# A change to a kernel

A Trainium2 kernel in raw Bass. Each change is traced through the code before it is run; then its result is given, and at the end why.

## The inputs

From the reference program:

~~~python
kernel_name = 'mk_xattn_ffn_d2_seqx_r8_d462a8'
~~~

The reference program's inputs, by name, type and shape:

~~~text
x: float32 [16, 128, 128]
ctx_1024: float32 [16, 128, 128]
L0_xattn_WQ: float32 [128, 128]
L0_xattn_WK: float32 [128, 128]
L0_xattn_WV: float32 [128, 128]
L0_xattn_WO: float32 [128, 128]
L0_xattn_bO: float32 [128]
L0_ffn_rw1: float32 [128, 128]
L0_ffn_rb1: float32 [128]
L0_ffn_rw2: float32 [128, 8]
L0_ffn_rb2: float32 [8]
L0_ffn_ew1: float32 [8, 128, 256]
L0_ffn_eb1: float32 [8, 256]
L0_ffn_ew2: float32 [8, 256, 128]
L0_ffn_eb2: float32 [8, 128]
L1_xattn_Wq: float32 [128, 128]
L1_xattn_bq: float32 [128]
L1_xattn_Wk: float32 [128, 128]
L1_xattn_bk: float32 [128]
L1_xattn_Wv: float32 [128, 128]
L1_xattn_bv: float32 [128]
L1_xattn_Wo: float32 [128, 128]
L1_xattn_bo: float32 [128]
L1_ffn_sim_matrix: float32 [128, 16]
L1_ffn_gates: float32 [16]
L1_ffn_q_proj: float32 [16, 128, 128]
L1_ffn_k_proj: float32 [16, 128, 128]
L1_ffn_v_proj: float32 [16, 128, 128]
L1_ffn_o_proj: float32 [16, 128, 128]
~~~

## The kernel

This version passes the check below. Parts that the changes do not touch are left out, as marked.

~~~python
import concourse.bass as bass
from concourse import mybir
from contextlib import ExitStack
import numpy as np
F32, F32R, BF16, U32 = mybir.dt.float32, mybir.dt.float32r, mybir.dt.bfloat16, mybir.dt.uint32
ALU = mybir.AluOpType
ACT = mybir.ActivationFunctionType
AX = mybir.AxisListType
B, S, D = 16, 128, 128
H, HD = 16, 8
KD = 4
QUADS, PER = 4, 4
# ... lines 13 to 15 left out
HC = H0 // 128
E1 = 16
G, GT = 4, 4
GW = GT * S
# ... lines 20 to 23 left out
def r2(ap):
    return ap.bitcast(F32)
class Core:
    def __init__(self, nc, ctx):
        self.nc, self.ctx, self.phases = nc, ctx, 0
        self.bank = [ctx.enter_context(nc.psum_tensor(f"bank{i}", [128, 512], F32)) for i in range(8)]
        self.rooms, self.ew_place, self.proj_place = ExitStack(), ExitStack(), ExitStack()
        self.x = self.sb("x_res", [128, B, D])
    def sb(self, name, shape, dt=F32):
        return self.ctx.enter_context(self.nc.sbuf_tensor(name, shape, dt))
# ... lines 34 to 36 left out
    def at(self, stack, name, shape, dt=F32):
        return stack.enter_context(self.nc.sbuf_tensor(f"{name}_{self.phases}", shape, dt))
# ... lines 39 to 49 left out
def chain(eng, sem):
    count = [0]
    def link(ins):
        count[0] += 1
        ins.then_inc(sem, 1)
        eng.wait_ge(sem, count[0])
    return link
PASSED = []
def stand(eng, sem, value):
    eng.wait_ge(sem, value)
    eng.sem_inc(PASSED[-1], 1)
def setup(nc, k, a):
    sb, sem = k.sb, k.sem
# ... lines 63 to 65 left out
    k.mask1 = sb("mask1", [128, S])
    k.mask_qk = sb("mask_qk", [128, PER, S], BF16)
    k.ones = sb("ones", [128, 128])
    k.iota = sb("iota", [128, E1])
# ... lines 70 to 75 stand in the diff
    loads = [(k.x[:], a["x"]), (k.ident[:], a["c_ident"]), (k.mask1[:], a["c_mask"]),
             (k.iota[:], a["c_iota"]), (k.rope[:], a["c_rope"])]
    for n in range(2):
        k.wq.append(sb(f"wq{n}", [128, 128]))
# ... lines 80 to 82 left out
    k.bq = sb("bq", [128, 128])
    k.bkv = sb("bkv", [128, 256])
    k.sim = sb("sim", [128, E1])
    k.gates = sb("gates", [128, E1])
# ... lines 87 to 96 left out
    k.sig = sb("sig", [128, E1])
# ... lines 98 to 119 left out
    s_load, s_pool, s_c, s_z = sem("setup_load"), sem("setup_pool"), sem("setup_dve"), sem("zeroed")
    with nc.Block() as block:
        @block.sync
        def _(sp):
            for dst, src in loads:
                sp.dma_start(dst, src).then_inc(s_load, 16)
            sp.wait_ge(s_load, 16 * len(loads))
            for group, done in zip(later, k.weights_in):
                for dst, src in group:
                    sp.dma_start(dst, src).then_inc(done, 16)
        @block.gpsimd
        def _(pool):
# ... lines 132 to 141 stand in the diff
            dve.tensor_copy(k.mask_qk[:], k.mask1[:].unsqueeze(1).broadcast_to([128, PER, S])).then_inc(s_c, 1)
            dve.wait_ge(s_c, 3)
def zero_pads(pool, k, done):
    for n in range(2):
        pool.memset(r2(k.kpad[n][:]), 0.0).then_inc(done, 1)
        pool.memset(r2(k.qpad[n][:]), 0.0).then_inc(done, 1)
        pool.memset(k.vaug[n][:], 0.0).then_inc(done, 1)
    pool.wait_ge(done, 6)
    for n in range(2):
# ... lines 151 to 160 stand in the diff
    k.qpad = [sb(f"qpad{n}", [128, H, SLOTS], F32R) for n in range(2)]
    k.kexp = [sb(f"kexp{n}", [128, QUADS, PER, S], F32R) for n in range(2)]
    k.q2exp = [sb(f"q2exp{n}", [128, QUADS, PER, S], F32R) for n in range(2)]
    k.vaug = [sb(f"vaug{n}", [128, H, SLOTS]) for n in range(2)]
    k.ctxc = sb("ctxc", [128, 2, S])
    k.qraw = sb("qraw", [128, 2, D])
    k.kvraw = sb("kvraw", [128, 2, 2 * D])
# ... lines 168 to 184 left out
    sb = k.room()
    k.tn, k.tT = sb("t", [128, B, D]), sb("tT", [128, B, S])
    k.stat16, k.mv16, k.rstd16 = sb("stat16", [128, B, 6]), sb("mv16", [128, B, 2]), sb("rstd16", [128, B])
    k.wT, k.wpad = sb("wT", [128, B * S], F32R), sb("wpad", [128, B, 128], F32R)
    k.lg, k.ex, k.sel, k.tmp, k.best = (sb(s, [128, B, E1]) for s in ("logits", "ex", "chosen", "tmp", "best"))
# ... lines 190 to 192 left out
    k.yT = sb("yT", [128, GW])
# ... lines 194 to 200 left out
        k.th, k.tl = sb("tT_high", [128, B, S], F32R), sb("tT_low", [128, B, S], F32R)
        k.silu = sb("router_silu", [128, G, GW])
def attention(nc, k, a, n):
    rope = n == 1
    if n:
        attention_room(k)
        s_z = k.sem("zeroed_again")
        with nc.Block() as block:
            @block.gpsimd
            def _(pool):
# ... lines 211 to 218 stand in the diff
    (xn_r, kv_r, kvc_r, xt_r, xtc_r, q_r, qc_r, kpad_r, ktr_r, kd_r, qpad_r, qtr_r, q1_r, vaug_r,
     s_r, max_r, slot_r, rez_r, q2tr_r, q2_r, st_r, exp_r, prob_r, pv_r, pvc_r, otr_r, on_r, ot_r, otc_r, op_r,
     res_r, var_r, rstd_r, kspin_r, khi_r, qspin_r, qhi_r, den_r, slot0_r, stat_r, bias_r, bo_r, qbias_r) = map(sem, (
        "xn", "kv", "kv_copied", "xT", "xT_copied", "q", "q_copied", "kpad", "k_turned", "kd",
        "qpad", "q_turned", "q1", "vaug", "scores", "max", "slots", "rezeroed", "q2_turned", "q2",
        "scoresT", "exp", "probs", "pv", "pv_copied", "pv_turned", "o", "oT", "oT_copied", "outproj",
        "residual", "var", "rstd", "k_spun", "k_high", "q_spun", "q_high", "den", "slot0", "stat", "k_bias", "x_bias", "q_bias"))
    kexp_r = [sem(f"kexp{m}") for m in range(2)]
    ctx_in = [sem(f"ctx_in{m}") for m in range(2)]
    q2exp_r = [sem(f"q2exp{m}") for m in range(2)]
    if n:
        prob_r = exp_r
    def early(b, by=2):
        return isinstance(b, int) and b < by
# ... lines 233 to 240 left out
    def isin(b):
        return not isinstance(b, int) or 0 <= b < B
    with nc.Block() as block:
        @block.sync
        def _(sp):
            def load_ctx(b, par):
                if not early(b):
                    stand(sp, kv_r, b - 1)
                sp.dma_start(k.ctxc[:, par, :], ctxT[:, bass.ds(b * S, S)]).then_inc(ctx_in[par], 16)
            def apart(dst, src, done):
                for j in range(PER):
                    rows = slice(SLOTS * j, SLOTS * (j + 1))
                    sp.dma_start(r2(dst[rows, :, j, :]), r2(src[rows, :, :])).then_inc(done, 16)
            def step(b, m):
                par, p, pp = m % 2, b + 1, 1 - m % 2
                if isin(b + 2):
                    load_ctx(b + 2, par)
                if isin(p):
                    stand(sp, kd_r, p + 1)
                    if not early(p):
                        sp.wait_ge(s_r, QUADS * (p - 1))
                    apart(k.kexp[pp], k.kd[(m + 1) % KD], kexp_r[pp])
                if isin(b):
                    stand(sp, q2_r, b + 1)
                    if not early(b):
                        sp.wait_ge(st_r, QUADS * (b - 1))
                    apart(k.q2exp[par], k.q2[par], q2exp_r[par])
            load_ctx(0, 0)
            steps(sp, step)
        @block.gpsimd
        def _(pool):
            def step(b, m):
                par, p, pp, s = m % 2, b + 1, 1 - m % 2, b - 1
                if isin(p + 1):
                    rstd(pool, k, p + 1, par, var_r, rstd_r)
# ... lines 276 to 291 stand in the diff
                    heads = lambda t: t.rearrange("p (h d) -> p h d", d=HD)
                    v = heads(k.kvraw[:, par, D:2 * D])
                    if rope:
                        pool.tensor_tensor(k.vaug[par][:, :, 0:HD], v, heads(k.bkv[:, D:2 * D]), ALU.add).then_inc(vaug_r, 1)
                    else:
# ... lines 297 to 302 stand in the diff
                        pool.affine_select(out=k.pt[q][:], in_=k.pt[q][:], compare_op=ALU.is_ge, fill=0.0, base=0,
                                           pattern=[[0, PER], [1, S]], channel_multiplier=-1).then_inc(prob_r, 1)
            rstd(pool, k, 0, 0, var_r, rstd_r)
            steps(pool, step)
        @block.scalar
        def _(act):
            def exps(s, quads):
                for q in quads:
                    act.wait_ge(st_r, QUADS * s + q + 1)
                    if not early(s, 1):
                        act.wait_ge(pv_r, QUADS * (s - 1) + q + 1)
                    act.activation(k.pt[q][:], ST[q % 2][:], ACT.Exp, scale=SCALE).then_inc(exp_r, 1)
            def step(b, m):
                par, p, pp, s, t = m % 2, b + 1, 1 - m % 2, b - 1, b - 2
                if isin(p):
                    act.wait_ge(kv_r, p + 1)
                    act.wait_ge(xt_r, p + 1)
                    if not early(p):
                        act.wait_ge(kpad_r, 2 * (p - 1))
                        act.wait_ge(vaug_r, p - 1)
                    act.activation(k.kvraw[:, pp, :], IN[:, 0:256], ACT.Copy).then_inc(kvc_r, 1)
                    if not early(p):
                        act.wait_ge(q_r, p - 1)
                    act.activation(k.xnT[:, pp, :], IN[:, 384:512], ACT.Copy).then_inc(xtc_r, 1)
                if isin(t):
                    act.wait_ge(pv_r, QUADS * (t + 1))
                    if not early(t):
                        act.wait_ge(otr_r, t - 1)
                    act.activation(k.pve[:, par, :], PV[:], ACT.Copy).then_inc(pvc_r, 1)
# ... lines 332 to 343 left out
                if isin(t):
# ... lines 345 to 347 left out
                    act.activation(k.ot[:, par, :], IN[:, 0:128], ACT.Copy).then_inc(otc_r, 1)
                if isin(s):
                    exps(s, (2, 3))
                if isin(b):
# ... lines 352 to 354 left out
                    act.activation(k.q2[par][:], TK[:], ACT.Copy).then_inc(q2_r, 1)
                if isin(p):
                    act.wait_ge(qtr_r, p + 1)
                    if not early(p):
                        act.wait_ge(s_r, QUADS * (p - 1))
                    act.activation(k.q1[pp][:], TQ[:], ACT.Copy).then_inc(q1_r, 1)
            steps(act, step)
        @block.vector
        def _(dve):
            def maxima(b, par, quads):
                for q in quads:
                    dve.wait_ge(s_r, QUADS * b + q + 1)
                    dve.tensor_reduce(k.negm[:, par, PER * q:PER * q + PER],
                                      SC[q % 2][:].rearrange("p (h s) -> p h s", s=S), AX.X, ALU.max,
                                      negate=True).then_inc(max_r, 1)
            def step(b, m):
# ... lines 371 to 376 stand in the diff
                    dve.wait_ge(otr_r, t + 1)
                    pv = TQ[:].rearrange("p (h d) -> p h d", d=SLOTS)
                    dve.reciprocal(k.rden[:, par, :], pv[:, :, HD]).then_inc(den_r, 1)
                    dve.wait_ge(den_r, t + 1)
                    if not early(t):
                        dve.wait_ge(ot_r, t - 1)
                    dve.tensor_tensor(k.on[:, par, :].rearrange("p (h d) -> p h d", d=HD), pv[:, :, 0:HD],
                                      k.rden[:, par, :].unsqueeze(2).broadcast_to([128, H, HD]), ALU.mult).then_inc(on_r, 1)
                if isin(b):
                    maxima(b, par, (2, 3))
                    dve.wait_ge(max_r, QUADS * (b + 1))
                    dve.wait_ge(qtr_r, b + 1)
                    slot = k.qpad[par][:, :, NEGMAX:NEGMAX + 2]
                    dve.tensor_copy(slot[:, :, 0], k.negm[:, par, :]).then_inc(slot0_r, 1)
# ... lines 391 to 406 stand in the diff
                    dve.wait_ge(op_r, t + 1)
                    dve.wait_ge(bo_r, t + 1)
                    xt = tile_of(k.x, t)
                    dve.tensor_tensor(xt, IN[:, 128:256], xt, ALU.add).then_inc(res_r, 1)
# ... lines 411 to 413 left out
        def _(pe):
            def step(b, m):
                par, p, pp, s, t = m % 2, b + 1, 1 - m % 2, b - 1, b - 2
                def pass1(quads):
                    for q in quads:
                        if not early(QUADS * b + q):
                            pe.wait_ge(max_r, QUADS * b + q - 1)
# ... lines 421 to 425 left out
                def pass2(quads):
                    for q in quads:
                        if not early(QUADS * s + q):
                            pe.wait_ge(exp_r, QUADS * s + q - 1)
                        pe.matmul(ST[q % 2][:], k.kd[(m - 1) % KD][:, q, :], k.q2exp[pp][:, q, :, :], start=True,
                                  stop=True).then_inc(st_r, 1)
                if isin(p):
                    pe.wait_ge(ctx_in[pp], 8 * (p - pp) + 16)
# ... lines 434 to 475 left out
                if isin(t):
                    pe.wait_ge(on_r, t + 1)
                    if isin(p):
                        pe.wait_ge(qc_r, p + 1)
# ... lines 480 to 494 left out
                if isin(p):
                    pe.wait_ge(qpad_r, 2 * (p + 1))
                    if isin(t):
                        pe.wait_ge(on_r, t + 1)
                    turn(pe, TQ, k.qpad[pp], k.identr, qtr_r)
            steps(pe, step)
def turn(pe, bank, pad, identr, done):
    for q in range(QUADS):
        mm = pe.matmul(bank[:, q * S:q * S + S], pad[:, PER * q:PER * q + PER, :], identr[:], start=True, stop=True)
    mm.then_inc(done, 1)
# ... lines 505 to 514 stand in the diff
    half = HD // 2
    cos = k.rope[:, 0:1, :].broadcast_to([128, H, HD])
    sin = k.rope[:, 1:2, :]
    eng.tensor_tensor(v(t1), v(src), cos, ALU.mult).then_inc(sem, 1)
    eng.tensor_tensor(v(t2)[:, :, 0:half], v(src)[:, :, half:HD], sin[:, :, 0:half].broadcast_to([128, H, half]),
                      ALU.mult).then_inc(sem, 1)
    eng.tensor_tensor(v(t2)[:, :, half:HD], v(src)[:, :, 0:half], sin[:, :, half:HD].broadcast_to([128, H, half]),
                      ALU.mult).then_inc(sem, 1)
    eng.wait_ge(sem, count + 3)
    eng.tensor_tensor(t1, t1, t2, ALU.add).then_inc(sem, 1)
    stand(eng, sem, count + 4)
    return t1
def tile_of(t, b):
    return t[:, b, :] if isinstance(b, int) else t[:, bass.ds(b, 1), :].rearrange("p a d -> p (a d)")
def rstd(pool, k, b, par, var_r, rstd_r):
    stand(pool, var_r, b + 1)
    pool.tensor_scalar(k.rstd[:, par, :], k.mv[:, par, 1:2], EPS, None, ALU.add).then_inc(rstd_r, 1)
# ... lines 532 to 546 left out
def after(eng, sem, value):
    if not (isinstance(value, int) and value <= 0):
        eng.wait_ge(sem, value)
def halves(k, n):
    return list(zip(k.p1[0:3], k.p1h, k.p1l)) if n else [(k.ew1, k.ew1h, k.ew1l), (k.ew2, k.ew2h, k.ew2l)]
def route(nc, k, n):
# ... lines 553 to 555 left out
     for_exp, exped, wpad_r, turned, out_r, high_r, low_r, sel_r, sq_r, n2_r, n2c_r, sn_r, gate_r) = map(sem, (
        "stat", "mv", "rstd", "pool_chain", "dve_chain", "t", "x_plus_t", "tT", "tT_out", "tT_high", "tT_low",
        "router_up", "router_silu", "logits", "row_norm", "wpad_zero", "for_exp", "exped", "wpad", "w_turned", "wT",
        "w_high", "w_low", "selectors", "sim_squared", "sim_norm2", "sim_norm2_out", "sim_normed", "gate_exp"))
    E = E1 if n else E0
    TR, HR, LG = k.bank[0:4], k.bank[4:6], k.bank[6]
    group = lambda t, g: t[:, g * GT:(g + 1) * GT, :]
    flat = lambda t: t.rearrange("p t s -> p (t s)")
# ... lines 564 to 566 left out
    weights = halves(k, n)
    with nc.Block() as block:
        @block.gpsimd
        def _(pool):
            link = chain(pool, pchain_r)
            pool.memset(r2(k.wpad[:]), 0.0).then_inc(pad_r, 1)
            rows = lambda first: k.ident[:, first:first + E].unsqueeze(2).broadcast_to([128, E, 128])
            pool.wait_ge(pad_r, 1)
            SEL = k.sel1 if n else k.sel0
            pool.tensor_tensor(SEL[:], rows(0), rows(E), ALU.add).then_inc(sel_r, 1)
            pool.wait_ge(sel_r, 1)
            pool.wait_ge(mv_r, B)
            var = k.mv16[:, :, 1]
            link(pool.tensor_scalar(k.rstd16[:], var, EPS, None, ALU.add))
            pool.tensor_tensor(k.rstd16[:], k.rstd16[:], k.mhalf[:], ALU.pow).then_inc(rstd_r, 1)
            pool.wait_ge(rstd_r, 1)
            if n:
                r = k.rn[:, 0, :]
                link(pool.tensor_tensor(r, k.rstd16[:], k.rstd16[:], ALU.mult))
                link(pool.tensor_tensor(r, r, var, ALU.mult))
                link(pool.tensor_scalar(r, r, float(D), TINY, ALU.mult, ALU.max))
                pool.tensor_tensor(r, r, k.mhalf[:], ALU.pow).then_inc(rn_r, 1)
                pool.wait_ge(n2c_r, 1)
                link(pool.tensor_tensor(k.nrm[:, 1, :], k.nrm[:, 0, :], k.mhalf[:, 0:E1], ALU.pow))
                pool.tensor_tensor(k.sn[:], k.sim[:], k.nrm[:, 1, :], ALU.mult).then_inc(sn_r, 1)
            for g in range(G):
                if n == 0:
                    pool.wait_ge(t_r, GT * (g + 1))
                    pool.tensor_tensor(group(k.x, g), group(k.x, g), group(k.tn, g), ALU.add).then_inc(kept_r, 1)
# ... lines 596 to 605 stand in the diff
            for b in range(B):
                dve.wait_ge(stat_r, b + 1)
                dve.bn_aggr(k.mv16[:, b, :], k.stat16[:, b, :]).then_inc(mv_r, 1)
            dve.wait_ge(mv_r, B)
            dve.wait_ge(rstd_r, 1)
# ... lines 611 to 621 stand in the diff
                dve.tensor_scalar(k.nrm[:, 0, :], LG[:, 0:E1], TINY, None, ALU.max).then_inc(n2c_r, 1)
                dve.wait_ge(gate_r, 1)
                link(dve.tensor_scalar(k.sig[:], k.sig[:], 1.0, None, ALU.add))
                link(dve.reciprocal(k.sig[:], k.sig[:]))
# ... lines 626 to 637 left out
            for place in range(2):
                at, first = k.top[:, place, :], k.top[:, 2, :]
# ... lines 640 to 656 left out
            dve.tensor_tensor(ex, lg, wide(top), ALU.subtract).then_inc(for_exp, 1)
            dve.wait_ge(exped, 1)
            link(dve.tensor_tensor(ex, ex, sel, ALU.mult))
            link(dve.tensor_reduce(k.rn[:, 1, :], ex, AX.X, ALU.add))
            link(dve.reciprocal(k.rn[:, 1, :], k.rn[:, 1, :]))
            link(dve.tensor_tensor(ex, ex, wide(k.rn[:, 1, :]), ALU.mult))
# ... lines 663 to 689 stand in the diff
        def _(pe):
            def logits(g):
                for t in range(GT):
                    b = g * GT + t
                    rows = k.silu[:, g, t * S:(t + 1) * S] if n == 0 else k.tT[:, b, :]
                    pe.wait_ge(hrc_r if n == 0 else ttc_r, g + 1)
                    if n:
                        pe.wait_ge(sn_r, 1)
                    pe.matmul(LG[:, b * E:(b + 1) * E], rows, k.sn[:] if n else k.rw2[:], start=True, stop=True)\
                      .then_inc(lg_r, 1)
            if n:
                pe.wait_ge(sq_r, 1)
                pe.matmul(LG[:, 0:E1], k.ones[:], k.sq[:], start=True, stop=True).then_inc(n2_r, 1)
            for g in range(G):
                for t in range(GT):
# ... lines 705 to 718 stand in the diff
                pe.wait_ge(th_r, G)
            for g in range(G):
                for t in range(GT):
# ... lines 722 to 728 stand in the diff
    pe.matmul(out, wh, xh, start=first, stop=False)
    pe.matmul(out, wl, xh, start=False, stop=False)
    return pe.matmul(out, wh, xl, start=False, stop=last)
def experts0(nc, k):
    sem = lambda s: k.sem(f"X0_{s}")
    WB, U, Y, T = k.bank[0:2], k.bank[2:4], k.bank[4], k.bank[5]
    wb_r, u_r, silu_r, hw_r, high_r, low_r, down_r, y_r, yc_r, yt_r, res_r = map(sem, (
        "wB", "up", "silu", "weighted", "high", "low", "down", "y", "y_copied", "yT", "residual"))
    N = E0 * HC
    LAG, Z = 4, 4
# ... lines 739 to 743 left out
    with nc.Block() as block:
        def low(eng, v):
            eng.tensor_tensor(k.zl[v % Z][:], k.hw[v % 2][:], r2(k.zh[v % Z][:]), ALU.subtract).then_inc(low_r, 1)
        @block.gpsimd
        def _(pool):
            with pool.Fori(0, G) as g:
                for v in range(N):
                    u = g * N + v
                    pool.wait_ge(high_r, u + 1)
                    low(pool, v)
        @block.vector
        def _(dve):
            def body(g):
                for v in range(N):
                    u = g * N + v
                    if v == LAG + 4 and not (isinstance(g, int) and g == 0):
                        dve.wait_ge(yt_r, g)
                        xg = k.x[:, bass.ds((g - 1) * GT, GT), :]
                        dve.tensor_tensor(xg, T[:].rearrange("p (t d) -> p t d", d=D), xg, ALU.add).then_inc(res_r, 1)
                    if isinstance(g, int) and g == G:
                        continue
                    e, c = v // HC, v % HC
                    if c == 0:
                        after(dve, wb_r, g * E0 + e + 1)
                    after(dve, silu_r, u + 1)
                    after(dve, low_r, u - 1)
                    dve.tensor_tensor(k.hw[c][:], k.hs[c][:], WB[e % 2][:], ALU.mult).then_inc(hw_r, 1)
            groups(dve, body)
        @block.scalar
        def _(act):
            def body(g):
                def high(u, v):
                    if isinstance(g, int) and u < 0:
                        return
                    act.wait_ge(hw_r, u + 1)
                    after(act, down_r, u + 1 - Z)
# ... lines 780 to 785 stand in the diff
                        after(act, hw_r, u - 1)
# ... lines 787 to 795 stand in the diff
            def body(g):
                first, end = isinstance(g, int) and g == 0, isinstance(g, int) and g == G
                def down(v, u):
                    e, c = v // HC, v % HC
                    if v == 0:
                        if not first:
# ... lines 802 to 804 left out
                    three(pe, Y[:], (k.ew2h[:, e, c, :], k.ew2l[:, e, c, :]), (k.zh[v % Z][:], k.zl[v % Z][:]),
                          False, v == N - 1).then_inc(down_r, 1)
                for v in range(N):
                    u = g * N + v
                    e, c = v // HC, v % HC
                    if not end:
# ... lines 811 to 815 left out
                        at = slice(c * 128, (c + 1) * 128)
# ... lines 817 to 819 left out
                    if v < LAG and not first:
                        down(N - LAG + v, u - LAG)
                        if v == LAG - 1:
                            pe.wait_ge(down_r, g * N)
                            pe.sem_inc(y_r, 1)
                    if v >= LAG and not end:
                        down(v - LAG, u - LAG)
                    if v == LAG + 2 and not first:
                        pe.wait_ge(yc_r, g)
# ... lines 829 to 833 left out
def experts1(nc, k, a):
    sem = lambda s: k.sem(f"X1_{s}")
    QKV, WB, A, M, O = k.bank[0:3], k.bank[3:5], k.bank[5], k.bank[6], k.bank[7]
    (wb_r, z_r, high_r, low_r, used_r, qkvc_r, qkv_r, owb_r, oz_r, oused_r, s_r, max_r, nms_r, exp_r, sum_r, p_r,
     pt_r, ptc_r, vn_r, vnc_r, o_r, oc_r, oT_r, oTc_r, out_r, put_r, sent_r) = map(sem, (
        "qkv_wB", "qkv_z", "qkv_high", "qkv_low", "qkv_used", "qkv_copied", "qkv", "o_wB", "o_z", "o_used", "scores",
# ... lines 840 to 846 stand in the diff
            with sp.Fori(0, G) as g:
                stand(sp, put_r, g + 1)
                sp.dma_start(a["out"][:, bass.ds(g * GT, GT), :], k.x[:, bass.ds(g * GT, GT), :]).then_inc(sent_r, 16)
            sp.wait_ge(sent_r, 16 * G)
        @block.gpsimd
        def _(pool):
            with pool.Fori(0, G) as g:
                for e in range(N):
                    pool.wait_ge(high_r, g * N + e + 1)
                    pool.tensor_tensor(k.zl[e % Z][:], k.hw[e % 2][:], r2(k.zh[e % Z][:]), ALU.subtract).then_inc(low_r, 1)
        @block.vector
        def _(dve):
            def add(g):
                dve.wait_ge(out_r, g + 1)
                xg = k.x[:, bass.ds(g * GT, GT), :]
                dve.tensor_tensor(xg, A[:].rearrange("p (t d) -> p t d", d=D), xg, ALU.add).then_inc(put_r, 1)
            def attend(g, stage):
                if stage == 0:
# ... lines 865 to 868 left out
                    dve.tensor_scalar(k.nm4[:, 0:GT], k.nm4[:, 0:GT], SCALE1, None, ALU.mult).then_inc(nms_r, 1)
                if stage == 1:
                    dve.wait_ge(exp_r, GT * (g + 1))
                    dve.reciprocal(k.nm4[:, 2 * GT:3 * GT], k.nm4[:, GT:2 * GT]).then_inc(sum_r, 1)
                    dve.wait_ge(sum_r, g + 1)
                    p3 = k.probs[:].rearrange("p (t s) -> p t s", s=S)
                    dve.tensor_tensor(p3, p3, k.nm4[:, 2 * GT:3 * GT].unsqueeze(2).broadcast_to([128, GT, S]), ALU.mult)\
                       .then_inc(p_r, 1)
                if stage == 2:
                    dve.wait_ge(o_r, g + 1)
# ... lines 879 to 896 stand in the diff
                    v = (g - 1) * N + e
# ... lines 898 to 908 stand in the diff
            def attend(g, stage):
                if stage == 0:
                    act.wait_ge(vn_r, g + 1)
                    act.activation(k.vt[:], M[:], ACT.Copy).then_inc(vnc_r, 1)
                if stage == 1:
                    act.wait_ge(nms_r, g + 1)
                    for t in range(GT):
                        act.activation(k.probs[:, t * S:t * S + S], A[:, t * S:t * S + S], ACT.Exp, scale=SCALE1,
                                       bias=k.nm4[:, t:t + 1], accum_out=k.nm4[:, GT + t:GT + t + 1]).then_inc(exp_r, 1)
                if stage == 2:
                    act.wait_ge(pt_r, g + 1)
                    act.activation(k.pT[:], M[:], ACT.Copy).then_inc(ptc_r, 1)
            def out(g):
                act.wait_ge(oT_r, g + 1)
# ... lines 923 to 948 stand in the diff
            tile = lambda x, t: x[:, t * S:t * S + S]
# ... lines 950 to 956 stand in the diff
                    pe.wait_ge(qkvc_r, 3 * (g + 1))
                    after(pe, put_r, g)
                    for t in range(GT):
                        mm = pe.matmul(tile(A, t), tile(k.qkv[0], t), tile(k.qkv[1], t), start=True, stop=True)
                    mm.then_inc(s_r, 1)
                    for t in range(GT):
# ... lines 963 to 975 left out
            def out(g):
                pe.wait_ge(oTc_r, g + 1)
                for t in range(GT):
# ... lines 979 to 1032 stand in the diff
    with nc.Block() as block:
        @block.sync
        def _(sp):
            for done, count in zip(k.weights_in, k.weight_loads):
                sp.wait_ge(done, 16 * count)
            sp.dma_start(a["out"], k.x[:]).then_inc(s_out, 16)
            sp.wait_ge(s_out, 16)
# ... lines 1040 to 1091 left out
~~~

## The check

Each version is built for the chip and then run in the instruction-level simulator with its race detector on. The run must end, and the outputs must be finite and agree with the reference within bounds. A version can fail by a data race, a semaphore race, a deadlock, NaN or inf, wrong values, a read of memory that it has not written, or a refusal by the build. The simulator fills memory that was never written with NaN and refuses most reads of bytes that still belong to an earlier tile.

## Change 1, to the kernel above

~~~diff
--- before.py
+++ after.py
@@ -70,6 +70,7 @@
     k.sel0 = sb("sel0", [128, E0, 128], F32R)
     k.sel1 = sb("sel1", [128, E1, 128], F32R)
     k.mhalf = sb("mhalf", [128, B])
+    k.zero = sb("zero", [128, QUADS])
     k.rope = sb("rope", [128, 2, HD])
     k.wq, k.wkv, k.wo, k.bo = [], [], [], []
     everywhere = lambda name: a[name].partition_broadcast(128)
@@ -132,10 +133,11 @@
             zero_pads(pool, k, s_z)
             pool.memset(k.ones[:], 1.0).then_inc(s_pool, 1)
             pool.memset(k.mhalf[:], -0.5).then_inc(s_pool, 1)
-            pool.wait_ge(s_pool, 2)
+            pool.memset(k.zero[:], 0.0).then_inc(s_pool, 1)
+            pool.wait_ge(s_pool, 3)
         @block.vector
         def _(dve):
-            zero_apart(dve, k)
+            zero_apart(dve, k.kexp + k.q2exp)
             dve.wait_ge(s_load, 16 * len(loads))
             dve.tensor_copy(k.identr[:], k.ident[:]).then_inc(s_c, 1)
             dve.tensor_copy(k.identb[:], k.ident[:]).then_inc(s_c, 1)
@@ -151,10 +153,9 @@
         pool.memset(r2(k.kpad[n][:, :, NEGMAX:NEGMAX + 2]), 1.0).then_inc(done, 1)
         pool.memset(k.vaug[n][:, :, HD], 1.0).then_inc(done, 1)
     pool.wait_ge(done, 10)
-def zero_apart(dve, k):
-    for n in range(2):
-        dve.memset(r2(k.kexp[n][:]), 0.0)
-        dve.memset(r2(k.q2exp[n][:]), 0.0)
+def zero_apart(dve, which):
+    for apart in which:
+        dve.memset(r2(apart[:]), 0.0)
 def attention_room(k):
     sb = k.room()
     k.kpad = [sb(f"kpad{n}", [128, H, SLOTS], F32R) for n in range(2)]
@@ -211,8 +212,12 @@
                 zero_pads(pool, k, s_z)
             @block.vector
             def _(dve):
-                zero_apart(dve, k)
+                zero_apart(dve, k.kexp)
                 dve.wait_ge(k.weights_in[0], 16 * k.weight_loads[0])
+            @block.scalar
+            def _(act):
+                for apart in k.q2exp:
+                    act.activation(apart[:], k.zero[:].unsqueeze(2).broadcast_to([128, QUADS, PER * S]), ACT.Copy)
     ctxT = a["ctxT"]
     IN, TK, TQ, SC, ST, PV = k.bank[0], k.bank[1], k.bank[2], k.bank[3:5], k.bank[5:7], k.bank[7]
     sem = lambda s: k.sem(f"L{n}_{s}")
@@ -276,16 +281,6 @@
                 if isin(s):
                     stand(pool, q2tr_r, s + 1)
                     pool.memset(r2(k.qpad[pp][:, :, NEGMAX:NEGMAX + 2]), 0.0).then_inc(rez_r, 1)
-                if isin(p):
-                    if not early(p):
-                        stand(pool, ktr_r, p - 1)
-                    stand(pool, kvc_r, p + 1)
-                    src = k.kvraw[:, pp, 0:D]
-                    if rope:
-                        pool.tensor_tensor(src, src, k.bkv[:, 0:D], ALU.add).then_inc(bias_r, 1)
-                        pool.wait_ge(bias_r, p + 1)
-                        src = spin(pool, k, src, 0, kspin_r, 4 * p)
-                    split(pool, k.kpad[pp], src, (0, 2), 1, khi_r, p, kpad_r)
                 if isin(b):
                     if not early(b):
                         stand(pool, pv_r, QUADS * (b - 1))
@@ -297,6 +292,16 @@
                         pool.tensor_copy(k.vaug[par][:, :, 0:HD], v).then_inc(vaug_r, 1)
                     pool.wait_ge(xn_r, b + 1)
                     pool.tensor_tensor(tile_of(k.x, b), tile_of(k.x, b), k.bo[n][:], ALU.add).then_inc(bo_r, 1)
+                if isin(p):
+                    stand(pool, qc_r, p + 1)
+                    if isin(s):
+                        stand(pool, rez_r, s + 1)
+                    src = k.qraw[:, pp, :]
+                    if rope:
+                        pool.tensor_tensor(src, src, k.bq[:], ALU.add).then_inc(qbias_r, 1)
+                        pool.wait_ge(qbias_r, p + 1)
+                        src = spin(pool, k, src, 1, qspin_r, 4 * p)
+                    split(pool, k.qpad[pp], src, (0, 1), 2, qhi_r, p, qpad_r)
                 if isin(s) and n == 0:
                     for q in range(QUADS):
                         stand(pool, exp_r, QUADS * s + q + 1)
@@ -371,6 +376,16 @@
                 par, p, pp, t = m % 2, b + 1, 1 - m % 2, b - 2
                 if isin(p + 1):
                     moments(dve, k, p + 1, par, stat_r, var_r)
+                if isin(p):
+                    if not early(p):
+                        dve.wait_ge(ktr_r, p - 1)
+                    dve.wait_ge(kvc_r, p + 1)
+                    src = k.kvraw[:, pp, 0:D]
+                    if rope:
+                        dve.tensor_tensor(src, src, k.bkv[:, 0:D], ALU.add).then_inc(bias_r, 1)
+                        dve.wait_ge(bias_r, p + 1)
+                        src = spin(dve, k, src, 0, kspin_r, 4 * p)
+                    split(dve, k.kpad[pp], src, (0, 2), 1, khi_r, p, kpad_r)
                 if isin(b):
                     maxima(b, par, (0, 1))
                 if isin(t):
@@ -391,16 +406,6 @@
                     dve.wait_ge(slot0_r, b + 1)
                     dve.tensor_tensor(slot[:, :, 1], k.negm[:, par, :], r2(slot[:, :, 0]), ALU.subtract)\
                        .then_inc(slot_r, 1)
-                if isin(p):
-                    dve.wait_ge(qc_r, p + 1)
-                    if not early(p):
-                        dve.wait_ge(rez_r, p - 1)
-                    src = k.qraw[:, pp, :]
-                    if rope:
-                        dve.tensor_tensor(src, src, k.bq[:], ALU.add).then_inc(qbias_r, 1)
-                        dve.wait_ge(qbias_r, p + 1)
-                        src = spin(dve, k, src, 1, qspin_r, 4 * p)
-                    split(dve, k.qpad[pp], src, (0, 1), 2, qhi_r, p, qpad_r)
                 if isin(p + 1):
                     normed(dve, k, p + 1, par, k.xn[:, par, :], rstd_r, xn_r, xt_r, b + 1)
                 if isin(t):
@@ -505,10 +510,10 @@
 def split(eng, pad, src, hi, lo, first, count, done):
     s3 = src.rearrange("p (h d) -> p h d", d=HD)
     at = lambda n: pad[:, :, n * HD:n * HD + HD]
-    eng.tensor_copy(at(hi[0]), s3).then_inc(first, 1)
+    slots = pad[:].rearrange("p h (s d) -> p h s d", d=HD)[:, :, hi[0]:hi[1] + 1:hi[1] - hi[0], :]
+    eng.tensor_copy(slots, s3.unsqueeze(2).broadcast_to([128, H, 2, HD])).then_inc(first, 1)
     stand(eng, first, count + 1)
-    eng.tensor_copy(at(hi[1]), r2(at(hi[0]))).then_inc(done, 1)
-    eng.tensor_tensor(at(lo), s3, r2(at(hi[0])), ALU.subtract).then_inc(done, 1)
+    eng.tensor_tensor(at(lo), s3, r2(at(hi[0])), ALU.subtract).then_inc(done, 2)
 def spin(eng, k, src, which, sem, count):
     t1, t2 = k.rt[:, which, 0, :], k.rt[:, which, 1, :]
     v = lambda x: x.rearrange("p (h d) -> p h d", d=HD)
@@ -596,10 +601,18 @@
             for i, (whole, high, low) in enumerate(weights):
                 pool.wait_ge(high_r, i + 1)
                 pool.tensor_tensor(low[:], whole[:], r2(high[:]), ALU.subtract).then_inc(low_r, 1)
+            if n == 0:
+                for g in range(G):
+                    pool.wait_ge(th_r, g + 1)
+                    pool.tensor_tensor(group(k.tl, g), group(k.tT, g), r2(group(k.th, g)), ALU.subtract).then_inc(tl_r, 1)
         @block.vector
         def _(dve):
             if n:
                 dve.wait_ge(k.weights_in[0], 16 * k.weight_loads[0])
+            @block.scalar
+            def _(act):
+                for apart in k.q2exp:
+                    act.activation(apart[:], k.zero[:].unsqueeze(2).broadcast_to([128, QUADS, PER * S]), ACT.Copy)
                 dve.tensor_tensor(k.sq[:], k.sim[:], k.sim[:], ALU.mult).then_inc(sq_r, 1)
             for b in range(B):
                 dve.bn_stats(k.stat16[:, b, :], k.x[:, b, :]).then_inc(stat_r, 1)
@@ -611,11 +624,6 @@
             for b in range(B):
                 dve.tensor_scalar(k.tn[:, b, :], k.x[:, b, :], k.mv16[:, b, 0:1], k.rstd16[:, b:b + 1],
                                   ALU.subtract, ALU.mult).then_inc(t_r, 1)
-            if n == 0:
-                for g in range(G):
-                    dve.wait_ge(ttc_r, g + 1)
-                    dve.wait_ge(th_r, g + 1)
-                    dve.tensor_tensor(group(k.tl, g), group(k.tT, g), r2(group(k.th, g)), ALU.subtract).then_inc(tl_r, 1)
             link = chain(dve, chain_r)
             if n:
                 dve.wait_ge(n2_r, 1)
@@ -663,27 +671,30 @@
             dve.wait_ge(pad_r, 1)
             link(dve.tensor_copy(k.wpad[:, :, 0:E], ex))
             dve.tensor_tensor(k.wpad[:, :, E:2 * E], ex, r2(k.wpad[:, :, 0:E]), ALU.subtract).then_inc(wpad_r, 1)
+            for g in range(1, G, 2):
+                dve.wait_ge(turned, g + 1)
+                dve.tensor_copy(k.wT[:, g * GW:(g + 1) * GW], TR[g][:]).then_inc(out_r, 1)
         @block.scalar
         def _(act):
             act.wait_ge(k.weights_in[n], 16 * k.weight_loads[n])
+            for whole, high, _ in weights:
+                act.activation(high[:], whole[:], ACT.Copy).then_inc(high_r, 1)
+            if n:
+                act.wait_ge(sq_r, 1)
+                act.activation(k.sig[:], k.gates[:], ACT.Exp, scale=-1.0).then_inc(gate_r, 1)
+            for g in range(G):
+                act.wait_ge(tt_r, GT * (g + 1))
+                act.activation(flat(group(k.tT, g)), TR[g][:], ACT.Copy).then_inc(ttc_r, 1)
             if n == 0:
                 for g in range(G):
-                    act.wait_ge(tt_r, GT * (g + 1))
-                    act.activation(flat(group(k.tT, g)), TR[g][:], ACT.Copy).then_inc(ttc_r, 1)
-                    act.activation(flat(group(k.th, g)), TR[g][:], ACT.Copy).then_inc(th_r, 1)
                     act.wait_ge(hr_r, g + 1)
                     act.activation(k.silu[:, g, :], HR[g % 2][:], ACT.Silu, bias=k.rb1[:]).then_inc(hrc_r, 1)
-            else:
-                act.wait_ge(sq_r, 1)
-                act.activation(k.sig[:], k.gates[:], ACT.Exp, scale=-1.0).then_inc(gate_r, 1)
                 for g in range(G):
-                    act.wait_ge(tt_r, GT * (g + 1))
-                    act.activation(flat(group(k.tT, g)), TR[g][:], ACT.Copy).then_inc(ttc_r, 1)
-            for whole, high, _ in weights:
-                act.activation(high[:], whole[:], ACT.Copy).then_inc(high_r, 1)
+                    act.activation(flat(group(k.th, g)), TR[g][:], ACT.Copy).then_inc(th_r, 1)
             act.wait_ge(for_exp, 1)
             act.activation(ex, ex, ACT.Exp).then_inc(exped, 1)
-            for g in range(G):
+            act.wait_ge(pad_r, 1)
+            for g in range(0, G, 2):
                 act.wait_ge(turned, g + 1)
                 act.activation(k.wT[:, g * GW:(g + 1) * GW], TR[g][:], ACT.Copy).then_inc(out_r, 1)
         @block.tensor
@@ -705,14 +716,13 @@
                     b = g * GT + t
                     pe.wait_ge(t_r, b + 1)
                     pe.transpose(TR[g][:, t * S:t * S + S], k.tn[:, b, :], k.ident[:]).then_inc(tt_r, 1)
-                if g and n:
-                    logits(g - 1)
+            for g in range(G):
                 if n == 0:
                     pe.wait_ge(ttc_r, g + 1)
                     after(pe, hrc_r, g - 1)
                     pe.matmul(HR[g % 2][:], k.rw1[:], flat(group(k.tT, g)), start=True, stop=True).then_inc(hr_r, 1)
-                    if g:
-                        logits(g - 1)
+                if g:
+                    logits(g - 1)
             logits(G - 1)
             pe.wait_ge(wpad_r, 1)
             if n == 0:
@@ -722,7 +732,7 @@
                     mm = pe.matmul(TR[g][:, t * S:t * S + S], k.wpad[:, g * GT + t, :], k.identr[:],
                                    start=True, stop=True)
                 mm.then_inc(turned, 1)
-ATTEND_PE, ATTEND_DVE, ATTEND_ACT = (3, 8, 11), (6, 9, 13), (6, 7, 10)
+ATTEND_PE, ATTEND_DVE, ATTEND_ACT = (3, 9, 12), (6, 10, 14), (6, 8, 11)
 OUT_PE, OUT_AT, ADD_AT = 1, 1, 2
 def three(pe, out, w, x, first, last):
     (wh, wl), (xh, xl) = w, x
@@ -780,6 +790,9 @@
                     act.activation(k.zh[v % Z][:], k.hw[v % 2][:], ACT.Copy).then_inc(high_r, 1)
                 for v in range(N):
                     u = g * N + v
+                    if v == LAG and not (isinstance(g, int) and g == 0):
+                        act.wait_ge(y_r, g)
+                        act.activation(k.yT[:], Y[:], ACT.Copy).then_inc(yc_r, 1)
                     if not (isinstance(g, int) and g == G):
                         e, c = v // HC, v % HC
                         after(act, u_r, u + 1)
@@ -787,9 +800,6 @@
                         act.activation(k.hs[c][:], U[c][:], ACT.Silu, bias=k.eb1[:, e, c:c + 1]).then_inc(silu_r, 1)
                     if not (isinstance(g, int) and g == G and v):
                         high(u - 1, (v - 1) % N)
-                    if v == LAG and not (isinstance(g, int) and g == 0):
-                        act.wait_ge(y_r, g)
-                        act.activation(k.yT[:], Y[:], ACT.Copy).then_inc(yc_r, 1)
             groups(act, body)
         @block.tensor
         def _(pe):
@@ -840,7 +850,6 @@
         "max", "neg_max", "exp", "sum", "probs", "probsT", "probsT_copied", "v_turned", "v_copied", "o", "o_copied",
         "outT", "outT_copied", "out", "out_put", "sent"))
     N, Z = E1, 4
-    known = lambda g, value: isinstance(g, int) and g == value
     with nc.Block() as block:
         @block.sync
         def _(sp):
@@ -879,18 +888,18 @@
                     dve.tensor_copy(k.oT[:], A[:]).then_inc(oc_r, 1)
             def body(g):
                 for e in range(N):
-                    if not known(g, G):
+                    if g != G:
                         v = g * N + e
                         dve.wait_ge(wb_r, v + 1)
                         after(dve, low_r, v - 1)
                         src = k.tT[:, bass.ds(g * GT, GT), :].rearrange("p t s -> p (t s)")
                         dve.tensor_tensor(k.hw[e % 2][:], src, WB[e % 2][:], ALU.mult).then_inc(z_r, 1)
-                    if not known(g, 0):
-                        if e == ADD_AT and not known(g, 1):
+                    if g != 0:
+                        if e == ADD_AT and g != 1:
                             add(g - 2)
                         if e in ATTEND_DVE:
                             attend(g - 1, ATTEND_DVE.index(e))
-                if known(g, 0):
+                if g == 0:
                     return
                 dve.wait_ge(oc_r, g)
                 for e in range(N):
@@ -898,11 +907,8 @@
                     dve.wait_ge(owb_r, v + 1)
                     after(dve, oused_r, v - 1)
                     dve.tensor_tensor(k.hs[e % 2][:], k.oT[:], WB[e % 2][:], ALU.mult).then_inc(oz_r, 1)
-            body(0)
-            body(1)
-            with dve.Fori(2, G) as g:
+            for g in range(G + 1):
                 body(g)
-            body(G)
             add(G - 1)
         @block.scalar
         def _(act):
@@ -923,26 +929,23 @@
                 act.activation(k.yT[:], O[:], ACT.Copy).then_inc(oTc_r, 1)
             def body(g):
                 for e in range(N):
-                    if not known(g, G):
+                    if g != G:
                         v = g * N + e
                         act.wait_ge(z_r, v + 1)
                         after(act, used_r, v + 1 - Z)
                         act.activation(k.zh[e % Z][:], k.hw[e % 2][:], ACT.Copy).then_inc(high_r, 1)
-                    if not known(g, 0):
-                        if e == OUT_AT and not known(g, 1):
+                    if g != 0:
+                        if e == OUT_AT and g != 1:
                             out(g - 2)
                         if e in ATTEND_ACT:
                             attend(g - 1, ATTEND_ACT.index(e))
-                if not known(g, G):
+                if g != G:
                     act.wait_ge(qkv_r, g + 1)
                     after(act, o_r, g)
                     for n in range(3):
                         act.activation(k.qkv[n][:], QKV[n][:], ACT.Copy).then_inc(qkvc_r, 1)
-            body(0)
-            body(1)
-            with act.Fori(2, G) as g:
+            for g in range(G + 1):
                 body(g)
-            body(G)
             out(G - 1)
         @block.tensor
         def _(pe):
@@ -950,7 +953,8 @@
             def weights(bank, e, g, done):
                 pe.matmul(bank[:], k.sel1[:, e, :], k.wT[:, bass.ds(g * GW, GW)], start=True, stop=True).then_inc(done, 1)
             def qkv_weights(g, e):
-                after(pe, z_r, g * N + e - 1)
+                if e >= 2 or g < 2:
+                    after(pe, z_r, g * N + e - 1)
                 weights(WB[e % 2], e, g, wb_r)
             def attend(g, stage):
                 if stage == 0:
@@ -979,54 +983,59 @@
                     mm = pe.transpose(tile(A, t), tile(k.yT, t), k.ident[:])
                 mm.then_inc(out_r, 1)
             def body(g):
-                if not known(g, G):
-                    if not known(g, 0) and not known(g, 1):
-                        pe.wait_ge(oz_r, (g - 1) * N)
-                    qkv_weights(g, 0)
-                    qkv_weights(g, 1)
+                def o_weights(e):
+                    if e >= 2:
+                        pe.wait_ge(oz_r, (g - 1) * N + e - 1)
+                    elif g != G:
+                        pe.wait_ge(z_r, g * N + N - 1 + e)
+                    else:
+                        pe.wait_ge(oz_r, (g - 1) * N - 1 + e)
+                    weights(WB[e % 2], e, g - 1, owb_r)
+                if g != G:
+                    if g < 2:
+                        qkv_weights(g, 0)
+                        qkv_weights(g, 1)
                     after(pe, qkvc_r, 3 * g)
                 for e in range(N):
-                    if not known(g, G):
+                    if g != G:
                         v = g * N + e
                         if e + 2 < N:
                             qkv_weights(g, e + 2)
+                        elif g != 0:
+                            o_weights(e + 2 - N)
                         pe.wait_ge(high_r, v + 1)
                         pe.wait_ge(low_r, v + 1)
                         for bank, high, low in zip(QKV, k.p1h, k.p1l):
                             mm = three(pe, bank[:], (high[:, e, :], low[:, e, :]), (k.zh[e % Z][:], k.zl[e % Z][:]),
                                        e == 0, e == N - 1)
                         mm.then_inc(used_r, 1)
-                    if not known(g, 0):
-                        if e == OUT_PE and not known(g, 1):
+                    if g != 0:
+                        if e == OUT_PE and g != 1:
                             out(g - 2)
                         if e in ATTEND_PE:
                             attend(g - 1, ATTEND_PE.index(e))
-                if not known(g, G):
+                if g != G:
                     pe.wait_ge(used_r, g * N + N)
                     pe.sem_inc(qkv_r, 1)
-                if known(g, 0):
+                if g == 0:
                     return
-                if not known(g, G):
-                    pe.wait_ge(z_r, g * N + N)
-                def o_weights(e):
-                    after(pe, oz_r, (g - 1) * N + e - 1)
-                    weights(WB[e % 2], e, g - 1, owb_r)
-                o_weights(0)
-                o_weights(1)
+                if g == G:
+                    o_weights(0)
+                    o_weights(1)
                 after(pe, oTc_r, g - 1)
                 for e in range(N):
                     v = (g - 1) * N + e
                     if e + 2 < N:
                         o_weights(e + 2)
+                    elif g + 1 < G:
+                        pe.wait_ge(oz_r, v + 1)
+                        qkv_weights(g + 1, e + 2 - N)
                     pe.wait_ge(oz_r, v + 1)
                     pe.matmul(O[:], k.p1[3][:, e, :], k.hs[e % 2][:], start=e == 0, stop=e == N - 1).then_inc(oused_r, 1)
                 pe.wait_ge(oused_r, g * N)
                 pe.sem_inc(oT_r, 1)
-            body(0)
-            body(1)
-            with pe.Fori(2, G) as g:
+            for g in range(G + 1):
                 body(g)
-            body(G)
             out(G - 1)
 def store(nc, k, a):
     s_out = k.sem("out")
~~~

### Trace

1. The diff, in its order.
 - setup adds `k.zero` [128, 4], memset by Pool; `s_pool` reaches 3.
 - `zero_apart` takes a list.
 - Attention for n=1: DVE zeroes `kexp`, ScalarE zeroes `q2exp` from `k.zero`.
 - K split moves from Pool to DVE, Q split from DVE to Pool (`kvraw`, `qraw`, `kpad`, `qpad`, `k.rt`).
 - `split` becomes one double-slot copy plus one subtract that increments `done` by 2.
 - route: `tl` subtract moves to Pool; a `@block.scalar` body with writes to `k.q2exp` appears inside the vector body, and the `sq` product now sits in it; half of the `wT` copies move to DVE; ScalarE and PE order change.
 - experts0: the Y copy moves earlier.
 - experts1: loops unrolled, bank waits rewritten, ATTEND indices shifted.

2. Setup. `k.zero` is written by `pool.memset(k.zero[:], 0.0)` and Pool waits `s_pool` at 3, three increments of 1. The first reader is the ScalarE activation in attention n=1, in a later Block, after all of attention 0 and route 0. `k.zero[:].unsqueeze(2).broadcast_to([128, 4, 512])` has the shape of `q2exp` flattened per quad: 4 × 512 against [4, 4, 128], the same 2048 elements. The bytes are written before that read.

3. `split`. Does the strided slice hit the right slots? For hi (0, 2), `0:3:2` gives slots 0 and 2, lo is 1. For hi (0, 1), `0:2:1` gives 0 and 1, lo is 2. `stand(eng, first, count + 1)` precedes the subtract, whose input is slot 0. The subtract adds 2 to `done`, so after tile p the value is 2(p+1), matching `pe.wait_ge(qpad_r, 2 * (p + 1))`. No intermediate odd value is waited on in the printed lines.

4. Engine swap. K on DVE: it waits `kvc_r` p+1 and `ktr_r` p-1, so `kpad[pp]` is free from tile p-2 and `kvraw` is copied. Q on Pool: `stand(pool, rez_r, s + 1)` with s = p-2 covers the rezero of `qpad[pp]`, itself behind `q2tr_r`, the last PE read of that buffer. `k.rt` is split by `which`, 0 on DVE and 1 on Pool, so the two spins do not share scratch.

5. Route, the nested body. After the change the text reads: `def _(dve): if n: dve.wait_ge(k.weights_in[0], ...)`, then at the same depth as `if n:`, `@block.scalar / def _(act): for apart in k.q2exp: act.activation(apart[:], ...)` and, inside that body, `dve.tensor_tensor(k.sq[:], k.sim[:], k.sim[:], ALU.mult).then_inc(sq_r, 1)`. Neither is under `if n:` any more, so route for n=0 also emits two ScalarE writes of `q2exp` and one DVE read of `sim`.

6. What bytes does `k.q2exp` name in route? `attention_room` begins `sb = k.room()` and allocates kpad, qpad, kexp, q2exp. The route buffers come from another `sb = k.room()` with `t`, `tT`, `stat16`, `mv16`, `rstd16`, `wT`, `wpad`, `logits`, and so on. That attention n=1 calls `attention_room(k)` again and rezeroes everything shows that the rooms replace one another; the body of `room` itself is left out. Taking SLOTS as 32 from `rows = slice(SLOTS * j, ...)` over four j: kpad is 2 × 2 KiB, qpad 4 KiB, kexp 2 × 8 KiB, so q2exp covers about 24 to 40 KiB of the room. In the route room tn is 0–8, tT 8–16, small statistics follow, wT starts near 16.6 KiB, wpad near 24.6 KiB for 8 KiB, then logits and its fellows. The stale `q2exp` lies over the end of wT, wpad and following buffers.

7. Is anything ordering those writes? Pool's first instruction in the block is `pool.memset(r2(k.wpad[:]), 0.0).then_inc(pad_r, 1)` with no wait. The nested ScalarE activations have no wait and no increment. Two engines write the same bytes without an edge. The Trainium skill's overview states that engines run in parallel and synchronize only through semaphores. The only later ScalarE wait on `pad_r`, `act.wait_ge(pad_r, 1)`, is far behind. Nothing in the printed lines closes this; the overlap depends on the layout just formed, and the printed sizes support it.

8. Second, `k.sim` at n=0. The wait `dve.wait_ge(k.weights_in[0], ...)` stays under `if n:`, and it was the wait guarding the `sim` product. The sync engine in setup issues the `later` loads without waiting. The `sim` product in route 0 therefore has no wait for the DMA in its own body; ScalarE's wait on `k.weights_in[n]` is in the same block on another engine. The DMA page of the Trainium skill says the completion semaphore is the ordering a kernel author has. The product thus lacks its direct wait, if `sim` is in that first group, as the n=1 wait implies.

9. Other route edits. `tl` on Pool waits `th_r` g+1; ScalarE does every `ttc` copy before any `th` copy in its FIFO, so `tT` is complete by then. PE waits `th_r` G before reusing `TR` when n=0. `wT`: DVE takes g = 1, 3, ScalarE 0, 2, each after `turned`, four increments of `out_r`. These hold.

10. experts1. `o_weights(0)` at e=14 waits `z_r` g·16+15: WB[0] was last read by the product e=14, which is increment 15. `o_weights(1)` waits 16. At the tail, `qkv_weights(g+1, 0)` follows `oz_r` v+1 with e=14, the last reader of WB[0]. At g=4, `oz_r` 47 and 48 are already behind. The bank reuse is ordered. In experts0 the Y copy waits `y_r` g, given by PE at slot LAG-1, so no cycle appears.

11. Weighing. A DVE instruction issued inside a ScalarE body, and a second scalar body in one Block, may instead be refused at build; the printed lines do not show that. What they do show is unordered writes over the route room's buffers and a read of `sim` no longer behind its wait. If the kernel builds, the race detector is expected to report first, in route for n=0; the zeroes could also damage values, but later.

Verdict before the run: it fails with a data race (chance of passing: 4 in 100).

### Result

The version failed with a data race.

~~~text
RaceCondition: Single-core race (core 0)
WRITE(q2exp0_1) without proper synchronization with prior op WRITE(wpad_3) which is Pool instruction #195, but this WRITE is only synchronized with Pool instructions through #194.
Prior Instruction I-3065 :  PL Memset out=[dt.float32@wpad_3_set:[[2048, 128], [1, 2048]]] mode=Const constant=0  update:S[R0_wpad_zero]++1
Current Instruction I-3098 : ACT Activation out=[dt.float32r@q2exp0_1_set:[[2048, 128], [1, 2048]]] in=[dt.float32@zero_set:[[4, 128], [1, 4], [0, 512]], 0, 1, 0] func=ActivationFunctionType.Copy 
~~~

## Trying a fix

Steps 5 to 7 found it. The prior write is the Pool memset of `wpad_3`, instruction #195; the ScalarE write of `q2exp0_1` is synchronized only through #194. A repair must remove the stray body from `route`, which also returns step 8's `sq` product under `if n:`.

~~~diff
--- before.py
+++ after.py
@@ -610,8 +610,4 @@
             if n:
                 dve.wait_ge(k.weights_in[0], 16 * k.weight_loads[0])
-            @block.scalar
-            def _(act):
-                for apart in k.q2exp:
-                    act.activation(apart[:], k.zero[:].unsqueeze(2).broadcast_to([128, QUADS, PER * S]), ACT.Copy)
                 dve.tensor_tensor(k.sq[:], k.sim[:], k.sim[:], ALU.mult).then_inc(sq_r, 1)
             for b in range(B):
~~~

No write of `q2exp` remains in `route`, and `sq` again follows its load wait, for n=1 only. The zeroing in attention's own Block stays, where the room is current. The patch adds no count and no space. The remaining risk is a fault in the reordered route or the unrolled `experts1` that this race hid; the waits traced there hold, so a pass is likely. Chance of passing: 93 in 100.

The patched version passed the check.

The pass confirms that the stray body in `route` was the fault behind this race; nothing was run on a chip. The patch cures it: the stale writes are gone, not merely ordered. The try's "must" was too strong, since a ScalarE wait on `pad_r` before the activations would also have ordered the reported pair; but `route` has no use for those writes. It gives up no overlap and no working part of the change, since attention's own Block keeps the ScalarE zeroing. The return of the `sq` product under `if n:` came in the same patch, so step 8's point was not tested alone.

## Why change 1 failed

The rule that decides the case is that two writes of the same bytes by two engines need an edge. It rests on the message and on the Trainium skill's overview, by which engines synchronize only through semaphores. Before the change `route` wrote nothing through `k.q2exp`, so Pool's `wpad` memset needed no wait against such a write, and the `k.sq` product stood under `if n:` behind its load wait.

On a chip (not run) the pair is truly unordered, but both sides write zero. The printed producers of later `wpad` and `wT` data wait on `exped`, which ScalarE issues after these activations. Other overlapped buffers are left out, so harm is unclear.

The trace in hindsight. Steps 5 to 7 decided it, and step 6's overlap holds (24 to 32 KiB for the first `q2exp` tensor against about 24.6 to 32.6 for `wpad`).

Step 2 is false: "The first reader is the ScalarE activation in attention n=1". I-3098 reads `zero` in route 0, earlier.

Step 6 assumed the room base and inferred SLOTS from the printed `rows` slice; the result supports the overlap. Step 8's point on `sim` assumes a load group that is not printed, and no run reported a race there; the patched version has the product under `if n:` again, behind its wait. Step 10's experts0 claim rested partly on left-out lines. Step 11's doubt about a build refusal is settled: it built. The patched version's pass bears out the other route edits and the unrolled `experts1`, as far as the check reaches.

To carry over. When a block is inserted into a body, check its depth against the surrounding `if` and whether each buffer it names still belongs to the current room. If another tensor now lies over those bytes, each access to the shared bytes by another engine needs an edge to the inserted write.
